# A change to a kernel

A Trainium2 kernel in raw Bass. Each change is traced through the code before it is run; then its result is given, and at the end why.

## The inputs

From the reference program:

~~~python
kernel_name = 'mk_xattn_ffn_d2_seqx_r8_12bbb5'
~~~

The reference program's inputs, by name, type and shape:

~~~text
x: float32 [4, 512, 128]
ctx_1024: float32 [4, 32, 128]
L0_xattn_ln_m_g: float32 [128]
L0_xattn_ln_m_b: float32 [128]
L0_xattn_ln_l_g: float32 [128]
L0_xattn_ln_l_b: float32 [128]
L0_xattn_Wq: float32 [128, 1024]
L0_xattn_Wkv: float32 [128, 2048]
L0_xattn_Wout: float32 [1024, 128]
L0_ffn_router_w: float32 [128, 8]
L0_ffn_router_b: float32 [8]
L0_ffn_w1: float32 [8, 128, 1024]
L0_ffn_w2: float32 [8, 512, 128]
L1_xattn_w_q: float32 [128, 128]
L1_xattn_w_kv: float32 [128, 16]
L1_xattn_w_concat: float32 [128, 128]
L1_ffn_Wr: float32 [128, 8]
L1_ffn_Wg: float32 [8, 128, 256]
L1_ffn_Wu: float32 [8, 128, 256]
L1_ffn_Wd: float32 [8, 256, 128]
~~~

## The kernel

This version passes the check below. Parts that the changes do not touch are left out, as marked.

~~~python
from contextlib import ExitStack
import concourse.bass as bass
from concourse import mybir
F32 = mybir.dt.float32
F32R = mybir.dt.float32r
I32 = mybir.dt.int32
U32 = mybir.dt.uint32
ALU = mybir.AluOpType
ACT = mybir.ActivationFunctionType
AX = mybir.AxisListType
P = 128
BANK = 512
EPS = 1e-5
class Steps:
    def __init__(self, sem, names):
        self.sem, self.names = sem, names
    def at(self, run, name):
        return self.sem, run * len(self.names) + self.names.index(name) + 1
# ... lines 19 to 28 left out
def build(nc, x, ctx, lnm_g, lnm_b, lnl_g, lnl_b, Wq, Wkv, Wout, rw, rb, w1, w2, cq, ckv, cc, Wr, Wg, Wu, Wd, out):
    B, S, D = x.shape
    M = ctx.shape[1]
    INNER = Wq.shape[1]
    DH = 64
    H = INNER // DH
    E = rw.shape[1]
# ... lines 36 to 41 left out
    KT = S // P
    TOPS_OF = TPB + 1
    PAIRS = H // 2
# ... lines 45 to 49 left out
    FIRST = [(0, *(-(-((w + 1) * k * S - E * (P - 1)) // P) - w for k in KNOWN[w][:-1])) for w in range(2)]
    EARLY = [FIRST[0][1], FIRST[1][1]]
    LAG = (1, 2)
    GROUP = 4
    RING = 12
    OTS = GROUP + 2
    ALL = B * PAIRS
    assert D == P and B * M == P and S == BANK and HC * M == BANK
    with ExitStack() as stack:
        def sb(name, *shape, dt=F32):
            return stack.enter_context(nc.sbuf_tensor(name, [P, *shape], dt))
        def sem(name):
            return stack.enter_context(nc.semaphore(name))
        X = sb("X", NT, D)
        NRM = sb("NRM", TPB, ROW)
        WC = sb("WC", 4, D)
        WKREP = WC[:, 3, :]
        CTX, CTXN, CT = (WC[:, i, :] for i in range(3))
# ... lines 68 to 72 left out
        IDENT = sb("IDENT", P)
        ONES = sb("ONES", P)
# ... lines 75 to 82 stand in the diff
        KCF = sb("KCF", PAIRS, P)
        TOPS = sb("TOPS", TPB, 2, 2)
        TOPT = sb("TOPT", P + 16 * TPB)
        MINUS = sb("MINUS", P, dt=F32R)
        with ExitStack() as queries:
            QF = queries.enter_context(nc.sbuf_tensor("QF", [P, GROUP, S], F32))
            TOPROW = queries.enter_context(nc.sbuf_tensor("TOPROW", [P, GROUP, S], F32R))
        BIG = sb("BIG", 3, KT * INNER)
        V = BIG[:, 1:3, :].rearrange("p k (t n) -> p k t n", t=KT)
        VC = sb("VC", B, PAIRS // GROUP, P)
# ... lines 93 to 99 stand in the diff
        RECS = sb("RECS", S, dt=F32R)
        SPREAD_F = PT[:, 2, 0, :].rearrange("p (a n) -> p a n", a=GROUP)
        MINUS_F = PT[:, 2, 1, 0:P]
        SPREAD = sb("SPREAD", GROUP, P, dt=F32R)
        OT = sb("OT", OTS, S)
# ... lines 105 to 124 left out
        LINB = sb("LINB", TILES_D)
        W_OF = sb("W_OF", TILES_D, dt=I32)
# ... lines 127 to 142 stand in the diff
        XG = sb("XG", RING, ROW)
        PASSED = sb("PASSED", TILES_D, E)
# ... lines 145 to 160 left out
        PSUM = stack.enter_context(nc.psum_tensor("PSUM", [P, 8, BANK], F32))
        W1G, W1U = BIG[:, 0, :], BIG[:, 1, :]
        WGUALL = BIG[:, 0, :]
        WDALL = BIG[:, 1, 0:E * 2 * F_D]
# ... lines 165 to 179 left out
        ld_ctx, ld_g, ld_wq, ld_wk, ld_wv, ld_wout, ld_r, ld_c = (
            sem(f"ld_{n}") for n in ("ctx", "g", "wq", "wk", "wv", "wout", "r", "c"))
        s_gt, s_gk = sem("gains_turned"), sem("gains_kept")
        ld_w1, ld_w2, ld_d1, ld_d2 = (sem(f"ld_{n}") for n in ("w1", "w2", "d1", "d2"))
# ... lines 184 to 189 left out
        CONST = Steps(sem("consts"), ["ident0", "ident", "half", "ones", "empty", "numbers", "topt", "minus0", "rows0", "spread0",
# ... lines 191 to 198 left out
        RUN_OF = {name: i for i, name in enumerate(runs)}
        LN = Steps(sem("ln"), ["stats", "aggr"])
        LNP = Steps(sem("ln_pool"), ["eps", "less", "rstd", "bias"])
        s_nrm = sem("normed")
        LNB = [Steps(sem(f"ln_{b}"), ["stats", "aggr"]) for b in range(B)]
        LNBP = [Steps(sem(f"ln_pool_{b}"), ["eps", "less", "rstd", "bias"]) for b in range(B)]
        s_nrmb = [sem(f"normed_{b}") for b in range(B)]
        turns = ["ctx", "raw", ("a", 0)]
        for b in range(B):
            turns += [("a", b + 1)] * (b + 1 < B) + [("r0", b - 1)] * (b > 0)
# ... lines 209 to 225 stand in the diff
        s_ps = sem("key_tiles_added")
        s_pv, s_ot = sem("pv"), sem("ot_kept")
# ... lines 228 to 230 left out
        R0 = ["xf", "logits", "top", "eq", "tie", "first", "hot", "diff", "run0", "run1", "run2", "run3", "place",
# ... lines 232 to 234 left out
        RD0 = Steps(sem("route_b_dve"), R0)
        RP0 = Steps(sem("route_b_pe"), ["logits", "count"])
        s_re0 = sem("route_b_exp")
        RD1 = [Steps(sem(f"route_d_dve{b}"), R1) for b in range(B)]
        RP1 = [Steps(sem(f"route_d_pe{b}"), ["turn", "logits", "count"]) for b in range(B)]
        RA1 = [Steps(sem(f"route_d_act{b}"), ["xf", "exp"]) for b in range(B)]
        s_copied = sem("row_copies")
        TABLES = Steps(sem("tables"), ["has", "used", "mul", "shift", "incl", "incl2", "passed", "moved", "row", "row_of",
                                       "exp", "w_of"])
        EARLY_TABLES = Steps(sem("early_tables"), ["has", "used", "mul", "shift", "incl", "incl2", "passed", "moved", "row",
                                                   "row_of", "exp", "w_of", "done", "next", "base"])
        MID_TABLES = Steps(sem("mid_tables"), EARLY_TABLES.names)
# ... lines 247 to 251 left out
        CMASKS = Steps(sem("masks"), ["one", "from", "head", "topc", "minus0", "minus1", "minus2", "minus3", "minus4"])
        CD = Steps(sem("kv_dve"), ["wk", "ctrep", "krep", "vrep", "mask4"])
        CP = Steps(sem("kv_pe"), ["k", "v"])
        s_kb, s_vb = sem("kb"), sem("vb")
        s_taken = [sem("taken_b"), sem("taken_d")]
        CPP = [Steps(sem(f"c_pe{b}"), ["turn", "q", "top", "topturn", "scores", "sums", "pv", "made"]) for b in range(B)]
        CPA = [Steps(sem(f"c_act{b}"), ["feat", "q", "toprow", "exp0", "exp1"]) for b in range(B)]
        CPD = [Steps(sem(f"c_dve{b}"), ["top0", "top1", "rec", "normed"]) for b in range(B)]
# ... lines 260 to 265 left out
        def put(i, at, name, a):
            beside[i].setdefault(at, []).append((name, a))
# ... lines 268 to 272 left out
        for b in range(B + 1):
            i = b * PAIRS
            if 2 <= b:
                put(i, "A", "r0_slot", b - 2)
                put(i, "D", "r0_send", b - 2)
            if b == B:
                break
            if b + 1 < B:
                put(i, "E", "a_stats", b + 1)
# ... lines 282 to 288 stand in the diff
                if g >= 0:
                    k = GROUP * (g + 1) + 1
                    for c in range(4):
                        put(k, f"O{c}", "one_over", (g, c))
                    put(k + 1, "P0", "spread", GROUP * g)
                    put(k + 1, "P2", "spread", GROUP * g + 2)
# ... lines 295 to 323 left out
        last = 2 * B - 1
        for at in ITERATION:
# ... lines 326 to 339 left out
        order_a, place, out_at, sums_at = [], 0, {}, {}
# ... lines 341 to 355 left out
        def scores_of(i):
            return SCORED["scores", (i, KT - 1)]
# ... lines 358 to 388 left out
        def scattered(g):
            return s_y[g % 8], 16 * (g // 8 + 1)
# ... lines 391 to 401 stand in the diff
            sp.dma_start(RW[:, 0, :], rw).then_inc(ld_r, 16)
            sp.dma_start(RW[:, 1, :], Wr).then_inc(ld_r, 16)
# ... lines 404 to 411 left out
            sp.wait_ge(*CTD.at(0, "raw"))
# ... lines 413 to 417 left out
            for which in range(2):
                view = LIST[which].rearrange("(n p) w -> p n w", p=P)
                sp.wait_ge(cleared[which], 64)
                with nc.allow_non_contiguous_dma(reason="one number of each row"):
# ... lines 422 to 428 stand in the diff
                             w2.rearrange("e (c p) n -> c p e n", p=P)[c]).then_inc(ld_w2, 16)
            def gates_of(first, end):
                sp.dma_start(W1G.rearrange("p (e n) -> p e n", e=E)[:, first:end, :],
                             w1[first:end, :, 0:F_B].rearrange("e p n -> p e n")).then_inc(ld_w1, 16)
            sp.wait_ge(s_sc, context_of(2 * B - 1))
            gates_of(0, E - 1)
            sp.wait_ge(s_sc, len(scored))
            gates_of(E - 1, E)
            for which in range(2):
                FF, n_tiles, before = stage(which)
                for j in range(n_tiles):
                    if j in FIRST[which]:
# ... lines 441 to 473 left out
        def pool_program(pool):
# ... lines 475 to 485 left out
            def constants():
# ... lines 487 to 509 left out
                for k in range(2):
                    pool.wait_ge(*CONST.at(0, f"spread{k}"))
                    for p in range(GROUP):
                        for half in range(2):
                            part = SPREAD_F[:, p, 64 * half:64 * half + 64]
# ... lines 515 to 559 left out
            for name, a, place, banks in order_a:
# ... lines 561 to 568 left out
                elif name == "scores" and a[1] in ((1, 2, 3) if a[0] < ALL - 1 else (1,)):
                    i, kt = a
# ... lines 571 to 599 left out
                elif name == "kv_spread":
                    pool.wait_ge(*CD.at(0, "mask4"))
                    for b in range(B):
                        pool.tensor_tensor(KBD[:, b, :, :], CMASK4[:, :].unsqueeze(2).broadcast_to([P, 4, M]),
                                           KREP[:, b * M:(b + 1) * M].unsqueeze(1).broadcast_to([P, 4, M]), ALU.mult).then_inc(s_kb, 1)
                        pool.tensor_tensor(VBD[:, b, :].rearrange("p (h d) -> p h d", h=4),
                                           ROWS_F[:, GROUP, 0:4].unsqueeze(2).broadcast_to([P, 4, DC]),
                                           VREP[:, b, :].unsqueeze(1).broadcast_to([P, 4, DC]), ALU.mult).then_inc(s_vb, 1)
# ... lines 608 to 625 left out
        def scalar_program(act):
            def normalise(run, j, src, dst, n, made=LNP, normed=s_nrm):
                act.wait_ge(*made.at(run, "bias"))
                for t in range(n):
                    last = act.activation(dst(t), src(t), ACT.Identity, scale=RSTD[:, j, t:t + 1], bias=NMR[:, j, t:t + 1])
                last.then_inc(normed, 1)
            def x_of(b):
                return lambda t: X[:, b * TPB + t, :]
# ... lines 634 to 642 stand in the diff
                               ACT.Copy).then_inc(s_kch, 1)
            def keep_weights(j):
                if j in (0, EARLY[0]):
                    act.wait_ge(*(TABLES if j else EARLY_TABLES).at(0, "w_of"))
                if j == 0:
                    act.wait_ge(ld_w1, 48)
                if j >= 2:
                    act.wait_ge(s_gu, j - 1)
                at = act.value_load(W_OF[0:1, j:j + 1], min_val=0, max_val=(E - 1) * BANK)
                act.activation(WS[:, 2 * (j % 2):2 * (j % 2) + 2, :], BIG[:, 0:2, bass.ds(at, BANK)], ACT.Copy).then_inc(s_ws, 1)
            def silu(which, j):
# ... lines 654 to 659 left out
            def keep_hidden(j):
                g = TILES_B + j
                act.wait_ge(s_th, j + 1)
                act.activation(HIDT[:, j % 4, 0:F_D], PSUM[:, tile_banks(1, j)[3], 0:F_D], ACT.Copy).then_inc(s_ht, 1)
            def experts(which, first):
                n_tiles = stage(which)[1]
                if which == 0:
                    keep_weights(first)
                    keep_weights(first + 1)
                for j in range(first, n_tiles + which):
                    if j < n_tiles:
                        silu(which, j)
                    if which == 0 and j + 2 < n_tiles:
# ... lines 673 to 693 stand in the diff
                if name == "values":
                    b, kt = a
                    act.wait_ge(s_vp, b * KT + kt + 1)
                    if b >= 2:
                        act.wait_ge(s_pv, (b - 1) * PAIRS)
                    act.activation(V[:, b % 2, kt, :].rearrange("p (a n) -> p a n", a=2), PSUM[:, place:place + 2, :],
                                   ACT.Copy).then_inc(s_v, 1)
                elif name == "context_values":
                    act.wait_ge(s_vctx, 1)
                    act.activation(VC[:, :, :, :].rearrange("p (a b) g n -> p a (b g n)", a=2), PSUM[:, place:place + 2, :],
                                   ACT.Copy).then_inc(s_vc, 1)
                elif name == "context_keys":
                    round_context_keys(a)
                elif name == "spread_rounded":
# ... lines 708 to 721 stand in the diff
                        act.wait_ge(s_sc, context_of(a // GROUP - 1))
                    act.activation(TOPROW[:, a % GROUP, :], PSUM[:, place, :], ACT.Copy).then_inc(s_toprow, 1)
                elif name == "scores":
                    i, kt = a
                    act.wait_ge(s_sc, SCORED[name, a])
# ... lines 727 to 734 stand in the diff
                elif name == "context_scores":
                    act.wait_ge(s_sc, context_of(a))
# ... lines 737 to 740 left out
                elif name == "pv" and a[1] == KT - 1:
# ... lines 742 to 745 left out
                    act.activation(OT[:, i % OTS, :], PSUM[:, 6, :], ACT.Copy).then_inc(s_ot, 1)
                elif name == "one_over" and a[1] == 0:
# ... lines 748 to 751 left out
                    act.activation(REC[0:64, :], PSUM[0:64, 7, :], ACT.Copy).then_inc(s_half, 1)
                elif name == "one_over" and a[1] == 3:
                    g = a[0]
                    act.wait_ge(s_rec, 4 * (g + 1))
# ... lines 756 to 763 stand in the diff
                    act.wait_ge(s_tr, TURN_OF["a", a] - 1)
                    normalise(RUN_OF["a", a], 0, x_of(a), nrm, TPB)
# ... lines 766 to 778 left out
            for name, a in order_c:
                if name == "c_norm":
                    normalise(0, a, x_of(a), lambda t: NORM[a][:, t, 0:D], TPB, LNBP[a], s_nrmb[a])
                elif name == "c_feat":
                    act.wait_ge(*CPP[a].at(0, "turn"))
                    act.activation(FEAT[a], PSUM[:, 6, :], ACT.Copy).then_inc(CPA[a].sem, 1)
                elif name == "c_q":
                    act.wait_ge(*CPP[a].at(0, "q"))
                    act.activation(QT[a], PSUM[:, 6, :], ACT.Copy).then_inc(CPA[a].sem, 1)
                elif name == "c_topturn":
# ... lines 789 to 791 left out
                    act.activation(TOPROWC, PSUM[:, 6, :], ACT.Copy).then_inc(CPA[a].sem, 1)
# ... lines 793 to 801 left out
                elif name == "r_turn":
                    act.wait_ge(*RP1[a].at(0, "turn"))
                    act.activation(FEAT[a], PSUM[:, 7, :], ACT.Copy).then_inc(RA1[a].sem, 1)
# ... lines 805 to 808 left out
                    act.activation(NORM2[a][:, :, D].bitcast(I32), TOKEN[:, NT + a * TPB:NT + (a + 1) * TPB], ACT.Copy).then_inc(s_copied, 1)
# ... lines 810 to 813 left out
        def vector_program(dve):
            def x_of(b):
                return lambda t: X[:, b * TPB + t, :]
# ... lines 817 to 833 stand in the diff
                for t in range(n):
# ... lines 835 to 841 left out
            mean_and_variance(RUN_OF["ctx"], 1, lambda t: CTX, 1)
            dve.wait_ge(ld_x[0], 16)
# ... lines 844 to 852 stand in the diff
                                PSUM[:, 7 - part, :]).then_inc(s_kcf, 1)
# ... lines 854 to 870 stand in the diff
                    dve.wait_ge(*steps.at(run, names[0]))
                    dve.tensor_tensor(tmp, vals, over_e(top), ALU.is_equal).then_inc(steps.sem, 1)
                else:
                    dve.wait_ge(*steps.at(run, names[1]))
                    dve.wait_ge(*CONST.at(0, "tie"))
                    dve.tensor_tensor(tmp, tmp, TIE[:, :, :], ALU.mult).then_inc(steps.sem, 1)
# ... lines 877 to 880 left out
            def route(which, step, b, steps, run, rows, bank):
# ... lines 882 to 890 left out
                if step == "logits":
                    dve.wait_ge(*(RP0.at(b, "logits") if which == 0 else RP1[b].at(0, "logits")))
# ... lines 893 to 955 left out
            def add_to_x(b, bank, made, added, before):
                xb = X[:, b * TPB:(b + 1) * TPB, :]
                dve.wait_ge(*made)
                if before:
                    dve.wait_ge(*before)
                dve.tensor_tensor(xb, xb, PSUM[:, bank, :].rearrange("p (t n) -> p t n", t=TPB), ALU.add).then_inc(added, 1)
            def tables(which, level, part):
                first = FIRST[which][level]
# ... lines 964 to 976 left out
                if part == "used":
                    dve.wait_ge(s_lin, 1)
                    dve.wait_ge(*CONST.at(0, "incl"))
# ... lines 980 to 986 stand in the diff
                        dve.wait_ge(*TABLES.at(0, "w_of"))
                    dve.wait_ge(*(RD0.at(known - 1, "run3") if which == 0 else RD1[known - 1].at(0, "run3")))
                    if early:
                        tell(dve.scalar_tensor_tensor(out=has, in0=RUN[0:1, which, known * TPB, :].unsqueeze(2).broadcast_to([1, E, NT]),
                                                      scalar=float(1 - P), in1=lin, op0=ALU.add, op1=ALU.is_gt))
# ... lines 992 to 1045 left out
            def gated(which, j):
# ... lines 1047 to 1051 left out
                dve.tensor_tensor(sl, sl, up, ALU.mult).then_inc(s_hid, 1)
            def scaled(which, j):
# ... lines 1054 to 1057 left out
                dve.tensor_scalar(YS[:, g % 8, :], PSUM[:, tile_banks(which, j)[2], 0:D], XG[:, g % RING, D + 1:D + 2], None,
                                  ALU.mult).then_inc(s_ysc, 1)
# ... lines 1060 to 1072 left out
            for name, a, place, banks in order_a:
                if name == "context_kept":
                    keep_context_keys(a)
                elif name == "counters":
                    dve.wait_ge(*CONST.at(0, "iota2"))
                    dve.tensor_scalar(TOKEN[:, NT:2 * NT], TOKEN_INTS, float(N), None, ALU.add)
                    dve.tensor_copy(TOKEN[:, 0:NT], TOKEN_INTS).then_inc(s_jp, 1)
# ... lines 1080 to 1090 stand in the diff
                    if i and c == 0:
                        dve.wait_ge(s_comb, i)
# ... lines 1093 to 1098 left out
                elif name == "max_turn":
                    dve.wait_ge(s_max, TOPS_OF * (a + 1))
# ... lines 1101 to 1106 left out
                elif name == "one_over":
                    g, c = a
                    cols = slice(c * P, (c + 1) * P)
                    if c == 0:
                        dve.wait_ge(s_half, g + 1)
                        dve.tensor_tensor(REC[0:64, :], REC[0:64, :], PSUM[64:128, 7, :], ALU.add).then_inc(s_sums, 1)
                        dve.wait_ge(s_sums, g + 1)
                    dve.reciprocal(REC[0:64, cols], REC[0:64, cols]).then_inc(s_rec, 1)
                    if c == 3:
# ... lines 1116 to 1119 left out
                        dve.tensor_tensor(RECS[64:128, :], REC[0:64, :], RECS[0:64, :].bitcast(F32), ALU.subtract).then_inc(s_recl, 1)
                elif name == "spread":
# ... lines 1122 to 1124 left out
                    dve.tensor_tensor(ot, ot, PSUM[:, place:place + 2, :], ALU.mult).then_inc(s_on, 1)
                elif name == "context_add":
# ... lines 1127 to 1131 left out
                    dve.tensor_tensor(ot, ot, PSUM[:, sums_at[a]:sums_at[a] + 2, :], ALU.add).then_inc(s_on, 1)
                elif name == "add":
                    add_to_x(a // 2, out_at[a], (s_out, a + 1), s_add, (s_add, a) if a % 2 else None)
                elif name == "a_stats":
                    dve.wait_ge(ld_x[a], 16)
# ... lines 1137 to 1151 stand in the diff
                elif name[0:3] == "r0_" and name not in ("r0_rstd", "r0_out"):
                    route(0, name[3:], a, RD0, a, [NRM], place)
                elif name == "e_tables":
                    for part in (TABLE_PARTS[0:4], (), ("columns",), ("done",))[a]:
                        tables(0, 0, part)
# ... lines 1157 to 1164 left out
                elif name == "kv_copies":
# ... lines 1166 to 1168 left out
                    dve.wait_ge(s_pv, ALL - 1)
                    dve.wait_ge(s_ps, 3 * (ALL - 1))
                    dve.wait_ge(*CTD.at(0, "raw"))
                    dve.tensor_copy(CTREP[:, :, :, :], CTRAW[:, :].rearrange("p (b k) -> p b k", b=B).unsqueeze(2).broadcast_to(
                        [P, B, 4, M])).then_inc(CD.sem, 1)
                elif name == "kv_kept":
# ... lines 1175 to 1178 left out
                    dve.tensor_reduce(CMASK4[:, :], CMASK[:, :].rearrange("p (c h) -> p h c", c=4), AX.X, ALU.add).then_inc(CD.sem, 1)
# ... lines 1180 to 1188 left out
            for name, a in order_c:
# ... lines 1190 to 1203 left out
                elif name == "c_pv":
# ... lines 1205 to 1210 left out
                    if a >= 2:
                        dve.wait_ge(*CPP[a - 2].at(0, "made"))
                    dve.tensor_tensor(OC[:, a % 2, :], PSUM[:, 4, :], REC[:, :], ALU.mult).then_inc(CPD[a].sem, 1)
# ... lines 1214 to 1232 left out
        def tensor_program(pe):
# ... lines 1234 to 1238 left out
            def release(banks, by):
                for bank in banks:
                    free[bank] = by
            def turned(bank, src, n, done):
                claim(bank)
# ... lines 1244 to 1253 stand in the diff
                    pe.matmul(PSUM[:, bank, :], MINUS[:, :], SPREAD[:, :, :], start=True, stop=True)
            column = [{}, {}]
            def read_column(which, j):
                column[which][j] = pe.value_load(W_OF[0:1, j:j + 1], min_val=0, max_val=(E - 1) * BANK)
            def turn_x(which, j):
# ... lines 1259 to 1265 left out
                pe.transpose(PSUM[:, bank, 0:P], XG[:, g % RING, 0:D], IDENT[:, :]).then_inc(s_tx, 1)
# ... lines 1267 to 1300 left out
            def down(which, j):
# ... lines 1302 to 1304 left out
                weights = W2ALL[:, :] if which == 0 else WDALL
# ... lines 1306 to 1332 left out
            pe.wait_ge(s_nrm, RUN_OF["ctx"] + 1)
# ... lines 1334 to 1338 left out
            def turn_nrm(run, bank, free_by):
                pe.wait_ge(s_nrm, run + 1)
                turned(bank, lambda t: NRM[:, t, 0:D], TPB, s_tr)
                free[bank] = free_by
            def context_keys(part):
# ... lines 1344 to 1357 stand in the diff
                    claim(*mine)
                if name == "context_keys":
                    context_keys(a)
                elif name == "values":
                    b, kt = a
# ... lines 1363 to 1403 stand in the diff
                            last = pe.matmul(PSUM[:, place + h, :], QH[r, i % 2, c * P:(c + 1) * P], KH[r, i % 2, :], start=True, stop=True)
                    else:
                        if i % GROUP == 0 and i < PAIRS:
# ... lines 1407 to 1412 left out
                    last.then_inc(s_top, 1)
                    release(mine, (s_max, TOPS_OF * i + c + 1))
                elif name == "max_turn":
# ... lines 1416 to 1419 left out
                    release(mine, (s_toprow, a + 1))
                elif name == "scores":
# ... lines 1422 to 1445 stand in the diff
                        if step:
                            pe.wait_ge(s_toprow, GROUP * (a + 1))
                        for p in range(GROUP):
                            for h in range(2):
                                r = slice(DH * h, DH * h + DH)
                                lhs = (KCF[r, half * GROUP + p, ctx_b], MINUS[r, 0:M].bitcast(F32))[step]
                                rhs = (QF[r, p, :], TOPROW[r, p, :].bitcast(F32))[step]
                                last = pe.matmul(PSUM[p * M:(p + 1) * M, place + h, :], lhs, rhs, start=step == 0, stop=step == 1)
                    last.then_inc(s_sc, 1)
                    release(mine, (s_exp, context_of(a)))
                elif name == "pv":
                    i, kt = a
                    b, pr = divmod(i, PAIRS)
                    if kt == 0:
                        pe.wait_ge(s_exp, scores_of(i))
                        pe.wait_ge(s_v, (b + 1) * KT)
# ... lines 1462 to 1464 left out
                    for h in range(2):
                        cols = slice((2 * pr + h) * DH, (2 * pr + h + 1) * DH)
# ... lines 1467 to 1486 left out
                elif name == "rows":
# ... lines 1488 to 1501 left out
                    if a == ALL - 1:
                        pe.wait_ge(s_exp, scores_of(a))
# ... lines 1504 to 1520 left out
                elif name == "out":
# ... lines 1522 to 1526 left out
                    for t in range(TPB):
                        for c in range(GROUP):
                            last = pe.matmul(PSUM[:, place, t * P:(t + 1) * P], OT[:, (GROUP * a + c) % OTS, t * P:(t + 1) * P],
                                             WOUT[:, (GROUP * a + c) % PAIRS, :], start=c == 0, stop=c == GROUP - 1)
# ... lines 1531 to 1537 stand in the diff
                    release(mine, free[place])
                elif name == "r0_logits":
# ... lines 1540 to 1545 left out
                    last.then_inc(RP0.sem, 1)
                    release(mine, RD0.at(a, "logits"))
                elif name == "r0_run":
# ... lines 1549 to 1553 left out
                    pe.matmul(PSUM[:, place, TPB * E:2 * TPB * E], ONES[:, :], hot, start=True, stop=True).then_inc(RP0.sem, 1)
# ... lines 1555 to 1669 left out
def kernel(**inputs):
# ... lines 1671 to 1680 left out
    shape = _np.shape(inputs["x"])
# ... lines 1682 to 1684 left out
~~~

## The check

Each version is built for the chip and then run in the instruction-level simulator with its race detector on. The run must end, and the outputs must be finite and agree with the reference within bounds. A version can fail by a data race, a semaphore race, a deadlock, NaN or inf, wrong values, a read of memory that it has not written, or a refusal by the build. The simulator fills memory that was never written with NaN and refuses most reads of bytes that still belong to an earlier tile.

## Change 1, to the kernel above

~~~diff
--- before.py
+++ after.py
@@ -75,8 +75,6 @@
         GAINS = sb("GAINS", 4)
         GROWS = WC[0:4, 3, :]
         XT = sb("XT", S)
-        CTH = sb("CTH", P, dt=F32R)
-        CTL = sb("CTL", P, dt=F32R)
         CTRAW = sb("CTRAW", P)
         WOUT = sb("WOUT", PAIRS, D)
         KCH = sb("KCH", PAIRS, P, dt=F32R)
@@ -93,7 +91,6 @@
         PT = sb("PT", 4, KT, S)
         PTT = PT[:, :, :, :].rearrange("p a k n -> p (a k n)").rearrange("p (r t h n) -> p r t h n", r=2, t=KT, h=2)
         PTC = sb("PTC", 2, 2, S)
-        WA = PT[:, 0:2, :, :].rearrange("p a k n -> p (a k n)")[:, 0:3 * INNER]
         PSUMS = sb("PSUMS", 2, 2, S)
         ROWS_F = sb("ROWS_F", GROUP + 1, 32)
         REC = sb("REC", S)
@@ -127,16 +124,13 @@
         KREP = PT[:, 1, 0, 0:P]
         VREP = sb("VREP", B, DC)
         with ExitStack() as first:
-            def sb1(name, *shape):
-                return first.enter_context(nc.sbuf_tensor(name, [P, *shape], F32R))
-            WH = sb1("WH", 3, INNER)
-            WL = sb1("WL", 3, INNER)
-            XTH = sb1("XTH", 2, S)
-            XTL = sb1("XTL", 2, S)
-            QH = sb1("QH", 2, S)
-            QL = sb1("QL", 2, S)
-            KH = sb1("KH", 2, S)
-            KL = sb1("KL", 2, S)
+            def sb1(name, *shape, dt=F32):
+                return first.enter_context(nc.sbuf_tensor(name, [P, *shape], dt))
+            WA = sb1("WA", 3, INNER)
+            XF = sb1("XF", 2, S)
+            QH = sb1("QH", 2, S, dt=F32R)
+            KH = sb1("KH", 2, S, dt=F32R)
+            KF = sb1("KF", 2, S)
         W2ALL = sb("W2ALL", E * F_B)
         SIL = sb("SIL", 3, BANK)
         XGT = sb("XGT", 3, P)
@@ -209,17 +203,15 @@
         turns += [("r0", B - 1)]
         TURN_OF = {name: i + 1 for i, name in enumerate(turns)}
         s_tr = sem("lane_turned")
-        CTD = Steps(sem("ctx_dve"), ["ct", "low", "raw"])
-        s_cth = sem("ctx_high")
-        XTD = Steps(sem("features_dve"), ["feat", "low"])
-        s_xth = sem("features_high")
-        s_wh, s_wl = sem("weights_high"), sem("weights_low")
+        CTD = Steps(sem("ctx_dve"), ["ct", "raw"])
+        s_xf = sem("features")
         s_const_r = sem("rounded_consts")
         s_spread = sem("spread")
         s_kc, s_kch, s_kcf = sem("context_keys"), sem("context_keys_high"), sem("context_keys_kept")
         s_vctx, s_vc = sem("v_ctx"), sem("v_ctx_kept")
         s_vp, s_v = sem("values"), sem("values_kept")
-        s_qk, s_qkh, s_qkl = sem("queries_keys"), sem("qk_high"), sem("qk_low")
+        s_qp, s_kp = sem("queries"), sem("keys")
+        s_qh, s_qf, s_kh, s_kf = sem("queries_rounded"), sem("queries_kept"), sem("keys_rounded"), sem("keys_kept")
         s_top, s_max, s_comb = sem("top_scores"), sem("half_max"), sem("row_max")
         s_topt, s_toprow = sem("max_turned"), sem("max_rows")
         s_sc, s_exp = sem("scores"), sem("exps")
@@ -282,7 +274,6 @@
                 put(i, "A", "a_rstd", b + 1)
                 put(i + 1, "D", "a_out", b + 1)
                 put(i + 3, "C", "a_turn", b + 1)
-                put(i + 3, "D", "a_split", b + 1)
                 for kt in range(KT):
                     put(i + 4 + kt, "V", "values", (b + 1, kt))
             for g in (2 * b - 1, 2 * b):
@@ -391,11 +382,11 @@
         def sync_program(sp):
             sp.dma_start(CTX, ctx.rearrange("b m d -> (b m) d")).then_inc(ld_ctx, 16)
             sp.dma_start(X[:, 0:TPB, :], x_v[:, 0]).then_inc(ld_x[0], 16)
-            sp.dma_start(WA[:, INNER:2 * INNER], Wkv[:, 0:INNER]).then_inc(ld_wk, 16)
+            sp.dma_start(WA[:, 1, :], Wkv[:, 0:INNER]).then_inc(ld_wk, 16)
             for i, v in enumerate((lnl_g, lnl_b, lnm_g, lnm_b)):
                 sp.dma_start(GROWS[i:i + 1, :], v.rearrange("(a d) -> a d", a=1)).then_inc(ld_g, 16)
-            sp.dma_start(WA[:, 0:INNER], Wq).then_inc(ld_wq, 16)
-            sp.dma_start(WA[:, 2 * INNER:3 * INNER], Wkv[:, INNER:2 * INNER]).then_inc(ld_wv, 16)
+            sp.dma_start(WA[:, 0, :], Wq).then_inc(ld_wq, 16)
+            sp.dma_start(WA[:, 2, :], Wkv[:, INNER:2 * INNER]).then_inc(ld_wv, 16)
             for b in range(1, B):
                 sp.dma_start(X[:, b * TPB:(b + 1) * TPB, :], x_v[:, b]).then_inc(ld_x[b], 16)
             sp.dma_start(WOUT[:, :, :], Wout.rearrange("(c p) n -> p c n", p=P)).then_inc(ld_wout, 16)
@@ -422,7 +413,7 @@
                     sp.dma_start(view[:, :, D:D + 1], NUMBERS[which].bitcast(F32).unsqueeze(2)).then_inc(cleared[which], 16)
             sp.wait_ge(s_pv, (B - 1) * PAIRS)
             sp.dma_start(W1U.rearrange("p (e n) -> p e n", e=E), w1[:, :, F_B:].rearrange("e p n -> p e n")).then_inc(ld_w1, 16)
-            sp.wait_ge(s_qk, ALL)
+            sp.wait_ge(s_kp, ALL)
             sp.wait_ge(s_vp, B * KT)
             for c in range(F_B // P):
                 sp.dma_start(W2ALL[:, :].rearrange("p (e c n) -> p c e n", e=E, c=F_B // P)[:, c],
@@ -634,9 +625,6 @@
             def nrm(t):
                 return NRM[:, t, 0:D]
             normalise(RUN_OF["ctx"], 1, lambda t: CTX, lambda t: CTXN, 1)
-            def round_weights(w, ld):
-                act.wait_ge(ld, 16)
-                act.activation(WH[:, w, :], WA[:, w * INNER:(w + 1) * INNER], ACT.Copy).then_inc(s_wh, 1)
             def round_context_keys(part):
                 act.wait_ge(s_kc, part + 1)
                 act.activation(KCH[:, part * GROUP:(part + 1) * GROUP, :].rearrange("p n m -> p (n m)"), PSUM[:, 7 - part, :],
@@ -673,21 +661,8 @@
                         keep_weights(j + 2)
                     if which == 1 and j > first:
                         keep_hidden(j - 1)
-            round_weights(1, ld_wk)
-            act.wait_ge(*CTD.at(0, "ct"))
-            act.activation(CTH[:, :], CT, ACT.Copy).then_inc(s_cth, 1)
-            round_weights(0, ld_wq)
             normalise(RUN_OF["a", 0], 0, x_of(0), nrm, TPB)
-            def split_features(b):
-                k = b % 2
-                act.wait_ge(*XTD.at(b, "feat"))
-                if b >= 2:
-                    act.wait_ge(s_qk, (b - 1) * PAIRS)
-                    act.wait_ge(s_vp, (b - 1) * KT)
-                act.activation(XTH[:, k, :], XT[:, :], ACT.Copy).then_inc(s_xth, 1)
             round_context_keys(0)
-            split_features(0)
-            round_weights(2, ld_wv)
             act.wait_ge(*CONST.at(0, "minus2"))
             act.activation(MINUS[:, :], MINUS_F, ACT.Copy).then_inc(s_const_r, 1)
             for name, a, place, banks in order_a:
@@ -708,14 +683,13 @@
                     act.wait_ge(*CONST.at(0, "spread"))
                     act.activation(SPREAD[:, :, :], SPREAD_F, ACT.Copy).then_inc(s_const_r, 1)
                 elif name == "qk":
-                    act.wait_ge(s_qk, a + 1)
+                    act.wait_ge(s_qp, a + 1)
                     if a >= 2:
-                        act.wait_ge(s_sc, scores_of(a - 2))
-                    act.activation(QH[:, a % 2, :], PSUM[:, place, :], ACT.Copy).then_inc(s_qkh, 1)
-                    act.activation(KH[:, a % 2, :], PSUM[:, place + 1, :], ACT.Copy).then_inc(s_qkh, 1)
+                        act.wait_ge(s_top, TOPS_OF * (a - 1))
+                    act.activation(QH[:, a % 2, :], PSUM[:, place, :], ACT.Copy).then_inc(s_qh, 1)
                     if a >= GROUP:
                         act.wait_ge(s_sc, context_of(a // GROUP - 1))
-                    act.activation(QF[:, a % GROUP, :], PSUM[:, place, :], ACT.Copy).then_inc(s_qkh, 1)
+                    act.activation(QF[:, a % GROUP, :], PSUM[:, place, :], ACT.Copy).then_inc(s_qf, 1)
                 elif name == "max_turn":
                     act.wait_ge(s_topt, a + 1)
                     if a >= GROUP:
@@ -727,8 +701,6 @@
                     if i >= 2 and kt == 0:
                         act.wait_ge(s_pv, i - 1)
                         act.wait_ge(s_ps, 3 * (i - 1))
-                    if i < 2 and kt == 0:
-                        act.wait_ge(s_wl, 3)
                     if i == 1 and kt == 0:
                         act.wait_ge(s_const_r, 2)
                     act.activation(PTT[:, i % 2, kt], PSUM[:, place:place + 2, :], ACT.Exp, scale=DH ** -0.5).then_inc(s_exp, 1)
@@ -756,8 +728,6 @@
                     if g:
                         act.wait_ge(s_bc, 4 * g)
                     act.activation(RECS[0:64, :], REC[0:64, :], ACT.Copy).then_inc(s_rech, 1)
-                elif name == "a_split":
-                    split_features(a)
                 elif name == "a_out":
                     if a >= 3:
                         act.wait_ge(*rows_done(0, a - 3))
@@ -817,17 +787,10 @@
             def features(b, bank):
                 dve.wait_ge(s_tr, TURN_OF["a", b])
                 dve.wait_ge(s_gk, 1)
-                if b > 0:
-                    dve.wait_ge(s_xth, b)
-                    dve.wait_ge(*XTD.at(b - 1, "low"))
-                if b > 2:
-                    dve.wait_ge(*RP0.at(b - 3, "logits"))
-                dve.tensor_scalar(XT[:, :], PSUM[:, bank, :], GAINS[:, 0:1], GAINS[:, 1:2], ALU.mult, ALU.add).then_inc(XTD.sem, 1)
-            def split_features(b):
-                k = b % 2
-                dve.wait_ge(s_xth, b + 1)
-                dve.wait_ge(*XTD.at(b, "feat"))
-                dve.tensor_tensor(XTL[:, k, :], XT[:, :], XTH[:, k, :].bitcast(F32), ALU.subtract).then_inc(XTD.sem, 1)
+                if b >= 2:
+                    dve.wait_ge(s_kp, (b - 1) * PAIRS)
+                    dve.wait_ge(s_vp, (b - 1) * KT)
+                dve.tensor_scalar(XF[:, b % 2, :], PSUM[:, bank, :], GAINS[:, 0:1], GAINS[:, 1:2], ALU.mult, ALU.add).then_inc(s_xf, 1)
             def mean_and_variance(run, j, src, n, lane=LN, normed=s_nrm):
                 if run:
                     dve.wait_ge(normed, run)
@@ -844,9 +807,6 @@
             mean_and_variance(RUN_OF["a", 0], 0, x_of(0), TPB)
             dve.wait_ge(s_gt, 1)
             dve.tensor_copy(GAINS[:, :], PSUM[:, 4, 0:4]).then_inc(s_gk, 1)
-            def rest_of_weights(w, nth):
-                dve.wait_ge(s_wh, nth)
-                dve.tensor_tensor(WL[:, w, :], WA[:, w * INNER:(w + 1) * INNER], WH[:, w, :].bitcast(F32), ALU.subtract).then_inc(s_wl, 1)
             def keep_context_keys(part):
                 dve.wait_ge(s_kch, part + 1)
                 dve.tensor_copy(KCF[:, part * GROUP:(part + 1) * GROUP, :].rearrange("p n m -> p (n m)"),
@@ -854,17 +814,10 @@
             dve.wait_ge(s_tr, TURN_OF["ctx"])
             dve.wait_ge(s_gk, 1)
             dve.tensor_scalar(CT, PSUM[:, 7, 0:P], GAINS[:, 2:3], GAINS[:, 3:4], ALU.mult, ALU.add).then_inc(CTD.sem, 1)
-            rest_of_weights(1, 1)
-            dve.wait_ge(s_cth, 1)
-            dve.wait_ge(*CTD.at(0, "ct"))
-            dve.tensor_tensor(CTL[:, :], CT, CTH[:, :].bitcast(F32), ALU.subtract).then_inc(CTD.sem, 1)
-            rest_of_weights(0, 2)
             dve.wait_ge(s_tr, TURN_OF["raw"])
             dve.tensor_copy(CTRAW[:, :], PSUM[:, 5, 0:P]).then_inc(CTD.sem, 1)
             features(0, 6)
             keep_context_keys(0)
-            split_features(0)
-            rest_of_weights(2, 3)
             def first_largest(steps, run, names, vals, top, hot, tmp, tmp2, part):
                 if part == 0:
                     dve.tensor_reduce(top, vals, AX.X, ALU.max).then_inc(steps.sem, 1)
@@ -980,7 +933,7 @@
                     if level:
                         dve.wait_ge(*table_made(which, FIRST[which][level - 1], "base"))
                     elif which == 0:
-                        dve.wait_ge(s_qk, ALL)
+                        dve.wait_ge(s_kp, ALL)
                         dve.wait_ge(s_vp, B * KT)
                     else:
                         dve.wait_ge(s_dn, TILES_B)
@@ -1080,11 +1033,11 @@
                     dve.wait_ge(*CONST.at(0, "iota1"))
                     dve.tensor_copy(LIN[:, :], INTS[1][:, :]).then_inc(s_lin, 1)
                 elif name == "qk":
-                    dve.wait_ge(s_qkh, 3 * a + 2)
-                    dve.tensor_tensor(KL[:, a % 2, :], PSUM[:, place + 1, :], KH[:, a % 2, :].bitcast(F32),
-                                      ALU.subtract).then_inc(s_qkl, 1)
-                    dve.wait_ge(s_qkh, 3 * a + 3)
-                    dve.tensor_tensor(QL[:, a % 2, :], PSUM[:, place, :], QH[:, a % 2, :].bitcast(F32), ALU.subtract).then_inc(s_qkl, 1)
+                    dve.wait_ge(s_kp, a + 1)
+                    if a >= 2:
+                        dve.wait_ge(s_sc, scores_of(a - 2))
+                    dve.tensor_copy(KH[:, a % 2, :], PSUM[:, place + 1, :]).then_inc(s_kh, 1)
+                    dve.tensor_copy(KF[:, a % 2, :], PSUM[:, place + 1, :]).then_inc(s_kf, 1)
                 elif name == "top":
                     i, c = a
                     dve.wait_ge(s_top, TOPS_OF * i + c + 1)
@@ -1137,15 +1090,11 @@
                     mean_and_variance(RUN_OF["a", a], 0, x_of(a), TPB)
                 elif name == "a_turn":
                     features(a, place)
-                elif name == "a_split":
-                    split_features(a)
                 elif name == "r0_stats":
                     dve.wait_ge(s_add, 2 * (a + 1))
                     mean_and_variance(RUN_OF["r0", a], 0, x_of(a), TPB)
                 elif name == "r0_turn":
                     dve.wait_ge(s_tr, TURN_OF["r0", a])
-                    dve.wait_ge(s_xth, min(a + 3, B))
-                    dve.wait_ge(*XTD.at(min(a + 2, B - 1), "low"))
                     if a:
                         dve.wait_ge(*RP0.at(a - 1, "logits"))
                     dve.tensor_copy(XT[:, :], PSUM[:, place, :]).then_inc(RD0.sem, 1)
@@ -1244,10 +1193,6 @@
                 for t in range(n):
                     last = pe.transpose(PSUM[:, bank, t * P:(t + 1) * P], src(t), IDENT[:, :])
                 last.then_inc(done, 1)
-            def three(dst, aH, aL, bH, bL):
-                pe.matmul(dst, aH, bH, start=True, stop=False)
-                pe.matmul(dst, aH, bL, start=False, stop=False)
-                return pe.matmul(dst, aL, bH, start=False, stop=True)
             def keep_busy(bank, n):
                 claim(bank)
                 for _ in range(n):
@@ -1344,14 +1289,13 @@
                 claim(7 - part)
                 for pr in range(part * GROUP, (part + 1) * GROUP):
                     c = slice(pr * P, (pr + 1) * P)
-                    last = three(PSUM[:, 7 - part, pr % GROUP * P:(pr % GROUP + 1) * P], WH[:, 1, c], WL[:, 1, c], CTH[:, :], CTL[:, :])
+                    last = pe.matmul(PSUM[:, 7 - part, pr % GROUP * P:(pr % GROUP + 1) * P], WA[:, 1, c], CT, start=True, stop=True)
                 last.then_inc(s_kc, 1)
                 free[7 - part] = s_kcf, part + 1
-            pe.wait_ge(s_cth, 1)
-            pe.wait_ge(*CTD.at(0, "low"))
-            pe.wait_ge(s_wl, 1)
+            pe.wait_ge(*CTD.at(0, "ct"))
+            pe.wait_ge(ld_wk, 16)
             context_keys(0)
-            turn_nrm(RUN_OF["a", 0], 6, XTD.at(0, "feat"))
+            turn_nrm(RUN_OF["a", 0], 6, (s_xf, 1))
             for name, a, place, banks in order_a:
                 mine = range(place, place + banks)
                 if name in TAKES_BANKS:
@@ -1363,41 +1307,40 @@
                     k = b % 2
                     cols = slice(kt * P, (kt + 1) * P)
                     if kt == 0:
-                        pe.wait_ge(*XTD.at(b, "low"))
+                        pe.wait_ge(s_xf, b + 1)
                         if b == 0:
-                            pe.wait_ge(s_wl, 3)
+                            pe.wait_ge(ld_wv, 16)
                     for n in range(2):
-                        c = slice(n * BANK, (n + 1) * BANK)
-                        last = three(PSUM[:, place + n, :], XTH[:, k, cols], XTL[:, k, cols], WH[:, 2, c], WL[:, 2, c])
+                        last = pe.matmul(PSUM[:, place + n, :], XF[:, k, cols], WA[:, 2, n * BANK:(n + 1) * BANK], start=True, stop=True)
                     last.then_inc(s_vp, 1)
                     release(mine, (s_v, b * KT + kt + 1))
                 elif name == "context_values":
                     for b in range(B):
                         ctx_b = slice(b * M, (b + 1) * M)
-                        for step, weights in enumerate((WH, WL)):
-                            for p in range(GROUP):
-                                last = pe.matmul(
-                                    PSUM[p * M:(p + 1) * M, place + b // 2, b % 2 * 2 * P:(b % 2 + 1) * 2 * P].rearrange("p (g n) -> p g n", g=2),
-                                    CT[:, ctx_b], weights[:, 2, :].bitcast(F32).rearrange("p (g q n) -> p g q n", g=2, q=GROUP)[:, :, p, :],
-                                    start=step == 0, stop=step == 1)
+                        for p in range(GROUP):
+                            last = pe.matmul(
+                                PSUM[p * M:(p + 1) * M, place + b // 2, b % 2 * 2 * P:(b % 2 + 1) * 2 * P].rearrange("p (g n) -> p g n", g=2),
+                                CT[:, ctx_b], WA[:, 2, :].rearrange("p (g q n) -> p g q n", g=2, q=GROUP)[:, :, p, :],
+                                start=True, stop=True)
                     last.then_inc(s_vctx, 1)
                     release(mine, (s_vc, 1))
                 elif name == "qk":
                     b, pr = divmod(a, PAIRS)
                     k, c = b % 2, slice(pr * P, (pr + 1) * P)
                     if pr == 0:
-                        pe.wait_ge(*XTD.at(b, "low"))
+                        pe.wait_ge(s_xf, b + 1)
                     if a == 0:
-                        pe.wait_ge(s_wl, 2)
-                    for w in range(2):
-                        last = three(PSUM[:, place + w, :], WH[:, w, c], WL[:, w, c], XTH[:, k, :], XTL[:, k, :])
-                    last.then_inc(s_qk, 1)
-                    release(mine, (s_qkl, 2 * a + 2))
+                        pe.wait_ge(ld_wq, 16)
+                    for w, made in enumerate((s_qp, s_kp)):
+                        pe.matmul(PSUM[:, place + w, :], WA[:, w, c], XF[:, k, :], start=True, stop=True).then_inc(made, 1)
+                    release(mine[0:1], (s_qf, a + 1))
+                    release(mine[1:2], (s_kf, a + 1))
                 elif name == "top":
                     i, c = a
                     b, pr = divmod(i, PAIRS)
                     if c == 0:
-                        pe.wait_ge(s_qkh, 3 * i + 2)
+                        pe.wait_ge(s_qh, i + 1)
+                        pe.wait_ge(s_kh, i + 1)
                     if c < TPB:
                         for h in range(2):
                             r = slice(DH * h, DH * h + DH)
@@ -1422,24 +1365,25 @@
                     i, kt = a
                     k, pr = i % 2, i % PAIRS
                     if kt == 0:
-                        pe.wait_ge(s_qkl, 2 * i + 2)
+                        pe.wait_ge(s_qf, i + 1)
+                        pe.wait_ge(s_kf, i + 1)
                         if i == 0:
                             pe.wait_ge(s_const_r, 1)
-                    for step in range(4):
-                        if (kt, step) == (0, 3):
+                    for step in range(2):
+                        if (kt, step) == (0, 1):
                             pe.wait_ge(s_toprow, i + 1)
                         for h in range(2):
                             r = slice(DH * h, DH * h + DH)
                             c = slice(kt * P, (kt + 1) * P)
-                            lhs = (KH[r, k, c], KL[r, k, c], KH[r, k, c], MINUS[r, :])[step]
-                            rhs = (QH[r, k, :], QH[r, k, :], QL[r, k, :], TOPROW[r, i % GROUP, :])[step]
-                            last = pe.matmul(PSUM[:, place + h, :], lhs, rhs, start=step == 0, stop=step == 3)
+                            lhs = (KF[r, k, c], MINUS[r, :])[step]
+                            rhs = (QF[r, i % GROUP, :], TOPROW[r, i % GROUP, :])[step]
+                            last = pe.matmul(PSUM[:, place + h, :], lhs, rhs, start=step == 0, stop=step == 1)
                     last.then_inc(s_sc, 1)
                     release(mine, (s_exp, SCORED[name, a]))
                 elif name == "context_scores":
                     b, half = divmod(a, 2)
                     ctx_b = slice(b * M, (b + 1) * M)
-                    pe.wait_ge(s_qkh, 3 * GROUP * (a + 1))
+                    pe.wait_ge(s_qf, GROUP * (a + 1))
                     if b == 0:
                         pe.wait_ge(s_kcf, half + 1)
                     for step in range(2):
@@ -1531,7 +1475,7 @@
                     last.then_inc(s_out, 1)
                     release(mine, (s_add, a + 1))
                 elif name == "a_turn":
-                    turn_nrm(RUN_OF["a", a], place, XTD.at(a, "feat"))
+                    turn_nrm(RUN_OF["a", a], place, (s_xf, a + 1))
                     release(mine, free[place])
                 elif name == "r0_turn":
                     turn_nrm(RUN_OF["r0", a], place, RD0.at(a, "xf"))
~~~

### Trace

1. The diff, hunk by hunk.
- CTH and CTL are dropped. WA leaves PT and becomes an fp32 tensor in the `first` stack. That stack now holds WA, XF, QH, KH, KF; WH, WL, XTH, XTL, QL, KL are gone.
- Semaphores: `CTD` becomes ct, raw; `s_xf`, `s_qp`, `s_kp`, `s_qh`, `s_qf`, `s_kh`, `s_kf` are new; `a_split` is unscheduled.
- SP: WA loads are re-indexed; the W2ALL load waits on `s_kp` instead of `s_qk`.
- ACT: weight and feature rounding are removed; `qk` writes QH and QF only; the `s_wl` wait before the exponentials goes.
- DVE: features go to XF; splits go; `qk` copies bank place+1 to KH and KF; `tables` waits on `s_kp`; `r0_turn` loses two waits.
- PE: `three` goes; context keys, values and qk become one fp32 matmul each; scores become KF by QF plus MINUS by TOPROW; context scores wait on `s_qf`.

2. Sizes. Values use `n in range(2)` blocks of BANK, so INNER = 1024, PAIRS = 8, KT = 4. The four row strips `p*M` of `context_values` give M = 32, B = 4, ALL = 32. WA is 3072 floats, and XF, QH, KH, KF are 1024 each: 7168 against 12288 before. No space problem arises from the stack shrinking; PT does not change.

3. CTD has two increments, ct then raw, in that order on DVE, so `at(0,"raw")` is 2. The counter matches. Context keys wait for ct and for `ld_wk` 16. Values wait `s_xf` b+1 and `ld_wv`; qk waits `s_xf` and `ld_wq`. Does context_values have its weight wait? It reads WA[2] and CT; its position against values(0,0) is in the left-out order. The old code relied on PE's earlier waits there too, but the printed lines do not settle its position.

4. XF reuse. Batch 2 writes slot 0 after `s_kp` ≥ 8 and `s_vp` ≥ 4, which are the last readers of batch 0. Batch 3 needs 16 and 8. Batches 0 and 1 use fresh slots. Closed by `dve.wait_ge(s_kp, (b - 1) * PAIRS)`.

5. QH, KH, KF reuse. ACT writes QH for a = 2 after `s_top` ≥ 5, all tops of pair 0. DVE writes KH and KF for a = 2 after `scores_of(0)`; scores(0) also needs toprow(0), which follows the tops of pair 0, so KH is free as well. A middle case, a = 17, has the same form: `s_top` ≥ 80 and scores of 15. These close.

6. QF now feeds scores as well as context scores. Does the ACT copy for pair a respect scores(a-4), which reads the same slot? The printed wait for a = 7 is `context_of(0)` and `s_top` ≥ 30, so top(5) is complete. Top(5) waits `s_kh` ≥ 6, and DVE's KH copy for pair 5 waits `scores_of(3)`. Scores(3) is thus finished before ACT rewrites slot 3. This reuse is ordered indirectly.

7. PSUM. Bank place is read by ACT for QH then QF and is released by `s_qf`; ScalarE is strict FIFO, as the Trainium skill's TensorE page states. Bank place+1 is read by DVE alone, KH then KF, and is released by `s_kf`. ACT and DVE touch different banks. In scores the fp32 step opens with `start` and the F32R step closes, over the whole bank.

8. Removed waits. XT is now written only in `r0_turn` and read by r0 logits; `RP0.at(a - 1, "logits")` remains. PT no longer holds WA, so the dropped `s_wl` wait protected nothing that remains. DVE's new wait on `scores_of(a - 2)` stood on ACT before DVE's own `qk` waits, so the dependency at that place is not new and no cycle shows.

9. QF against its overlay. QF and TOPROW are allocated in `queries`, which closes just before BIG. Each is 4 × 512 = 2048 floats, so QF covers BIG columns 0 to 2047 and TOPROW 2048 to 4095; together they are BIG[:, 0, :], of 4096 floats, which is W1G. Expert stride there is BANK = 512 (`(E - 1) * BANK`), so E = 8. Expert 3's gate columns 1536 to 2047 are QF slot 3.

10. Who writes them? `sp.wait_ge(s_sc, context_of(2 * B - 1))` then `gates_of(0, E - 1)` writes columns 0 to 3583, covering all QF slots and TOPROW slots 0 to 2. Only `gates_of(E - 1, E)`, columns 3584 to 4095, TOPROW slot 3, waits for `len(scored)`. Before the change QF was last read by context_scores(7), so the first wait was enough. The last pair, 31, used TOPROW slot 3 in its later scores, which explains the second wait.

11. Now scores(31, kt) has `rhs = (QF[r, i % GROUP, :], ...)[step]` with 31 % 4 = 3. It reads columns 1536 to 2047 up to scores(31, 3). Is the first gate load after that? It waits only for the eighth context score, `context_of(7)`. The exact position in `order_a` is left out, yet two separate waits make sense only if `context_of(7)` is smaller than `len(scored)`, with scores of pair 31 after it. Could the other SP waits cover it? `s_kp` ≥ 32 and `s_vp` ≥ 16 precede the scores of 31; `s_pv` ≥ 24 is far earlier. No line orders the DMA behind the remaining scores.

12. Slots 0 to 2 of QF pair with scores 28 to 30, whose TOPROW slots are already covered by the first wait in the passing code, so they are ordered. Only slot 3 is exposed.

13. A second place: W2ALL is 8 × 4 × 128 = 4096 floats, now exactly WA and XF, and its waits cover their last readers. SIL falls on QH and half of KH, XGT on KH, XG on the end of KH and on KF. KF is read until scores(31, 3), while the `tables` wait still names only `s_kp` and `s_vp`. The waits of the gathers into XG are left out, so this stays a possibility.

14. Weighing. The operands are legal and the semaphore counts agree. The first fault met should be the SP load of w1 gates into QF slot 3 while PE still reads it for pair 31, two accesses nothing orders. The race detector needs no unlucky timing to report it. Wrong values would be a consequence only. The forecast is a data race.

Verdict before the run: it fails with a data race (chance of passing: 9 in 100).

### Result

The version failed with a data race.

~~~text
RaceCondition: Single-core race (core 0)
WRITE(BIG) without proper synchronization with prior op READ(QF) which is PE instruction #1946, but this WRITE is only synchronized with PE instructions through #1941. The current op is SDMA packets on HWDGE queue of SP (qSPDynamicHW) engines 0,1,2,3,4,5,6,7,8,9,10,11,12,13,14,15 (#34 on engine 0).
Prior Instruction I-8902 :  PE Matmult wait:S[keys_kept]>=32 out=[dt.float32@PSUM_set+2048:[[4096, 128], [1, 512]]] in=[dt.float32@QF_set+1536:[[2048, 64], [1, 512]], dt.float32@KF_set+512:[[1024, 64], [1, 128]]] start_tensor_calc=True stop_tensor_calc=False tile_size=(64, 128) tile_position=(0, 0) 
Current Instruction I-96 :  SP DMACopy wait:S[scores]>=132 out=[dt.float32@BIG_set:[[12288, 128], [512, 7], [1, 512]]] in=[dt.float32@in_L0_ffn_w1_set:[[1024, 128], [131072, 7], [1, 512]]] queue=qSPDynamicHW mode=Copy oob_is_err=True cce_op=AluOpType.bypass single_packet=False ant_dge_precooked=True  update:S[ld_w1]+=16
~~~

## Trying a fix

Step 11 of the trace found it: the SP write, waiting for `scores` ≥ 132, covers seven experts, and the PE read at `QF_set+1536` is slot 3. Expert 3 must therefore wait for `len(scored)`; splitting at 3 keeps two gate loads, hence `ld_w1` at 48.

~~~diff
--- before.py
+++ after.py
@@ -423,7 +423,7 @@
                              w1[first:end, :, 0:F_B].rearrange("e p n -> p e n")).then_inc(ld_w1, 16)
             sp.wait_ge(s_sc, context_of(2 * B - 1))
-            gates_of(0, E - 1)
+            gates_of(0, 3)
             sp.wait_ge(s_sc, len(scored))
-            gates_of(E - 1, E)
+            gates_of(3, E)
             for which in range(2):
                 FF, n_tiles, before = stage(which)
~~~

The early load now writes columns 0 to 1535, QF slots 0 to 2; the later one writes slot 3 and all of TOPROW after every score matmul. Counts and space stay as they were. The remaining risk is XG over KF, whose loads are in left-out lines: they are likely behind the same SP wait. PASSED starts beyond KF, since XG has at least 130 columns a row. A pass is more likely than not. Chance of passing: 80 in 100.

The patched version passed the check.

The run confirms that holding expert 3's gates until the final score count closes the race; the patched version was not run on a chip. It adds more order than needed: experts 4 to 6, over TOPROW slots 0 to 2, were already safe after the first wait, so their load now waits for pair 31's scores without need. The forecast guessed at left-out XG waits; the pass reports no race there but does not show which wait orders them.

## Why change 1 failed

The rule, from the code and the run, is that a write into shared bytes must be ordered after their last reader. In the starting kernel the early gate load kept it: `scores` read QH and QL, outside BIG, and QF was last read by `context_scores`, the very count that SP waited for.

A chip could be harmed too: the Trainium skill's overview page says engines run in parallel and synchronise only through semaphores, so weights could land in QF before PE reads it (not run).

The trace in hindsight. Steps 9 to 11 decided it, and they hold. Step 11 inferred from the two separate waits that `context_of(7)` is below the final count. The printed 132 settles that, against 32 × 4 + 8 = 136: the four score groups of pair 31 were outstanding.

Step 12's claim that only slot 3 of QF is exposed fits the patched version, which still loads slots 0 to 2 after the first wait.

Step 13's doubt about XG over KF rested on left-out gather waits. The patched version keeps that overlay and the `tables` wait, and the check reported nothing there. Step 3's left-out position of `context_values` likewise drew no report.

To carry over. When a change adds a later reader to an overlaid buffer, recompute for each slot the last read before every write that reuses those bytes, and check that a wait orders the write after that read, directly or through other waits.
